# A change to a kernel

A Trainium2 kernel in raw Bass. Each change is traced through the code before it is run; then its result is given, and at the end why.

## The inputs

From the reference program:

~~~python
kernel_name = 'mk_audio_tower_d1_tok_audfeat512_r4_c4c472'
~~~

The reference program's inputs, by name, type and shape:

~~~text
x: float32 [32, 125, 23]
L0_tok_W: float32 [128, 115]
L0_tok_b: float32 [128]
L0_tok_gamma: float32 [128]
L0_tok_beta: float32 [128]
L0_attn_edge_index: int32 [2, 8192]
L0_attn_edge_attr: float32 [8192, 3]
L0_attn_q_w: float32 [128, 128]
L0_attn_q_b: float32 [128]
L0_attn_k_w: float32 [128, 128]
L0_attn_k_b: float32 [128]
L0_attn_v_w: float32 [128, 128]
L0_attn_v_b: float32 [128]
L0_attn_o_w: float32 [128, 128]
L0_attn_o_b: float32 [128]
L0_attn_eb_w: float32 [8, 3]
L0_attn_eb_b: float32 [8]
L0_ffn_Wr: float32 [128, 8]
L0_ffn_br: float32 [8]
L0_ffn_W1: float32 [8, 128, 512]
L0_ffn_b1: float32 [8, 512]
L0_ffn_W2: float32 [8, 512, 128]
L0_ffn_b2: float32 [8, 128]
~~~

## The kernel

This version passes the check below. Parts that the changes do not touch are left out, as marked.

~~~python
from contextlib import ExitStack
import numpy as np
import concourse.bass as bass
from concourse import mybir
F32 = mybir.dt.float32
BF16 = mybir.dt.bfloat16
I32 = mybir.dt.int32
ALU = mybir.AluOpType
ACT = mybir.ActivationFunctionType
AX = mybir.AxisListType
EPS = 1e-5
B, TF, DI = 32, 125, 23
CTX = 5
L = TF - CTX + 1
N = B * L
D = 128
H, HD = 8, 16
HB = 32
HG = 4
SEG = (L - 1) // 4
RUN = (SEG + CTX) * DI
CH = 4 * L
NCH = N // CH
PL = 2 * L
NP = B // 2
NEDGE = 8192
EF = NEDGE // 128
EG = 8
E, F = 8, 512
FC = F // 128
NT = (N + E * 127) // 128
RING = 8
NOROW = 8192
CAP = 4352
XT = NT - -(-N // 128)
WX = E + D + 1
ROW = 2 * D + 2
GROUPS = tuple((b, 4) for b in range(0, B // 2, 4)) + tuple((b, 2) for b in range(B // 2, B, 2))
NG = len(GROUPS)
def build(nc, x, tok_W, tok_b, gamma, beta, edge_index, edge_attr, q_w, q_b, k_w, k_b, v_w, v_b, o_w, o_b,
          eb_w, eb_b, Wr, br, W1, b1, W2, b2, out):
    with ExitStack() as ctx:
        def sb(name, shape, dt=F32):
            return ctx.enter_context(nc.sbuf_tensor(name, shape, dt))
        def sem(name):
            return ctx.enter_context(nc.semaphore(name))
        region_d = nc.dram_tensor("region_d", [E * CAP + XT * 128, ROW], F32, kind="Internal").ap()
        psS = ctx.enter_context(nc.psum_tensor("psS", [128, 4, 512], F32))
        psO = ctx.enter_context(nc.psum_tensor("psO", [128, 512], F32))
        psU = ctx.enter_context(nc.psum_tensor("psU", [128, 512], F32))
        psB = ctx.enter_context(nc.psum_tensor("psB", [128, 2, 512], F32))
        banks = [psS[:, 0, :], psS[:, 1, :], psS[:, 2, :], psS[:, 3, :], psO[:, :], psU[:, :],
                 psB[:, 0, :], psB[:, 1, :]]
        ident = sb("ident", [128, 128])
        before = sb("before", [128, 128], BF16)
        ones_bf = sb("ones_bf", [128, 128], BF16)
        slot_iota = sb("slot_iota", [128, 128], BF16)
        rank8 = sb("rank8", [128, E])
        tile_starts = sb("tile_starts", [1, B - 1])
        tile_iota = sb("tile_iota", [1, NT])
        tile_rows = sb("tile_rows", [1, NT])
        idX = sb("idX", [128, WX])
        owX = sb("owX", [128, WX])
        base_row = sb("base_row", [1, 4, E], BF16)
        ones_e = sb("ones_e", [1, E])
        pads = sb("pads", [128, ROW])
        col_iota = sb("col_iota", [128, EF * EG])
        minus_half = sb("minus_half", [128, 2])
        tokW_sb = sb("tokW_sb", [128, CTX * DI])
        tokWT = sb("tokWT", [128, 128])
        proj_in = sb("proj_in", [128, 4, D])
        qwT = sb("qwT", [128, H * HB])
        kwT = sb("kwT", [128, H * HB])
        vwT = sb("vwT", [128, D])
# ... lines 75 to 79 left out
        col3 = sb("col3", [128, 5])
        ob_bc = sb("ob_bc", [128, WX])
        br_bc = sb("br_bc", [128, E])
        ebw_bc = sb("ebw_bc", [128, 3 * H])
        ebb_bc = sb("ebb_bc", [128, H])
# ... lines 85 to 114 left out
        h0T = sb("h0T", [128, PL])
        h0k = sb("h0k", [128, 2, WX])
        sq1 = sb("sq1", [128, 2, D])
        sq2 = sb("sq2", [128, 2, D])
# ... lines 119 to 126 left out
        V = sb("V", [128, 2, 2, H, HB])
        nmax = sb("nmax", [128, 128])
        PT = sb("PT", [128, 2, HG, 2, L])
        OTs = sb("OTs", [128, 2, L])
        rden = sb("rden", [128, H])
        on = sb("on", [128, D])
        oT = sb("oT", [128, L])
        ss2 = sb("ss2", [128, 4])
        var2 = sb("var2", [128, 4])
        rs2 = sb("rs2", [128, 4])
        rows = sb("rows", [128, B, E + ROW])
        lg = sb("lg", [128, 8, E])
# ... lines 139 to 142 left out
        seen = sb("seen", [128, NG + 1, E], BF16)
# ... lines 144 to 150 left out
        dlim = sb("dlim", [1, 2, E])
# ... lines 152 to 176 left out
        s_S, s_half, s_nT, s_ST, s_PV, s_bT, s_OT, s_P = map(sem, "s_S s_half s_nT s_ST s_PV s_bT s_OT s_P".split())
        s_h0, s_xn_T, s_k, s_q, s_V = map(sem, "s_h0 s_xn_T s_k s_q s_V".split())
        s_max, s_rd, s_on, s_qm, s_h1, s_sq2, s_x2 = map(sem, "s_max s_rd s_on s_qm s_h1 s_sq2 s_x2".split())
        s_kT, s_Vs, s_lg, s_sq1 = map(sem, "s_kT s_Vs s_lg s_sq1".split())
        s_exp, s_OTs, s_oT, s_h0T, s_h0k, s_xT, s_qs = map(sem, "s_exp s_OTs s_oT s_h0T s_h0k s_xT s_qs".split())
        s_v1, s_r1, s_xn, s_h0b, s_v2, s_r2 = map(sem, "s_v1 s_r1 s_xn s_h0b s_v2 s_r2".split())
        s_top = sem("s_top")
        r_oh, r_sum, r_seen, r_rank, r_pick, r_pos, r_cnt, r_chain, r_eid, r_row, r_again, r_mask, f_si = map(
            sem, "r_oh r_sum r_seen r_rank r_pick r_pos r_cnt r_chain r_eid r_row r_again r_mask f_si".split())
# ... lines 186 to 192 left out
        N_CONST = 20
        N_COLS, N_ROWS = 5, 4
        STEPS = B + 6
        def ranked(g):
            b0, nb = GROUPS[g]
            return b0 + nb + 4
        def scatter_step(b):
            g = next(n for n, (b0, nb) in enumerate(GROUPS) if b0 <= b < b0 + nb)
            return ranked(g) + 1 + b - GROUPS[g][0]
        def has(t, back, n=B):
            return 0 <= t - back < n
        psJ = psS[:, :, :].rearrange("p b (h n) -> p (b h) n", n=256)
        def score_set(t):
            return psJ[0:L, t % 2 * HG:t % 2 * HG + HG, :].rearrange("p j (a n) -> p j a n", a=2)[:, :, :, 0:L]
        block = ctx.enter_context(nc.Block())
        @block.sync
        def _(sp):
# ... lines 210 to 217 left out
            for n, v in enumerate((q_b, k_b)):
                sp.dma_start(qk_row[0:1, n, :].rearrange("p (h c) -> p h c", c=HB)[:, :, 0:HD],
                             v.rearrange("(a h c) -> a h c", a=1, c=HD)).then_inc(l_qkb, 16)
            for t, v in ((br_bc, br), (ebb_bc, eb_b)):
                sp.dma_start(t[:, :], v.partition_broadcast(128)).then_inc(l_rows, 16)
# ... lines 223 to 230 left out
            sp.dma_start(region_d[0:E * CAP, :].rearrange("(e r) c -> r e c", r=CAP)[0:128, :, :],
                         pads[:, :].unsqueeze(1).to_broadcast([128, E, ROW])).then_inc(d_pads, 16)
            sp.dma_start(region_d[E * CAP:E * CAP + XT * 128, :].rearrange("(n r) c -> r n c", r=128),
                         pads[:, :].unsqueeze(1).to_broadcast([128, XT, ROW])).then_inc(d_pads, 16)
            sp.wait_ge(d_rows, 16 * B)
            sp.wait_ge(d_pads, 32)
# ... lines 237 to 244 left out
        def _(pool):
            pool.memset(qk_row[:, :, :], 0.0).then_inc(s_rowset, 1)
            pool.wait_ge(s_rowset, 1)
            pool.memset(qk_row[:, 0, :].rearrange("p (h c) -> p h c", c=HB)[:, :, HD:HD + 1], 4.0).then_inc(s_rowset, 1)
            for g in range(2):
                pool.memset(qk_row[:, 1, g * 128:(g + 1) * 128].rearrange("p (h c) -> p h c", c=HB)[:, :, HD + 1 + g:HD + 2 + g],
                            1.0).then_inc(s_rowset, 1)
            pool.memset(ident[:, :], 0.0).then_inc(s_const, 1)
            pool.memset(before[:, :], 1.0).then_inc(s_const, 1)
            pool.memset(ones_bf[:, :], 1.0).then_inc(s_const, 1)
            pool.memset(ones_e[:, :], 1.0).then_inc(s_const, 1)
            pool.memset(minus_half[:, :], -0.5).then_inc(s_const, 1)
            pool.memset(qwT[:, :], 0.0).then_inc(s_const, 1)
            pool.memset(kwT[:, :], 0.0).then_inc(s_const, 1)
            pool.memset(bias_pad[:, :], 0.0).then_inc(s_const, 1)
            pool.memset(V[:, :, :, :, HD + 1:HB], 0.0).then_inc(s_const, 1)
            pool.memset(V[:, :, :, :, HD:HD + 1], 1.0).then_inc(s_const, 1)
            pool.memset(idX[:, E + D:WX], 1.0 / D).then_inc(s_const, 1)
            pool.memset(nmax[:, :], 0.0).then_inc(s_const, 1)
            fl = dict(allow_small_or_imprecise_dtypes=True)
# ... lines 265 to 282 left out
            pool.iota(part0[:, :], pattern=[[0, 1]], base=0, channel_multiplier=1, **fl).then_inc(s_colio, 1)
            pool.memset(seen[:, 0, :], 0.0).then_inc(s_colio, 1)
            pool.iota(base_e[:, :], pattern=[[CAP, E]], base=0, channel_multiplier=0, **fl).then_inc(s_colio, 1)
            pool.memset(lim[:, E:E + 1], float(E * CAP + XT * 128)).then_inc(s_colio, 1)
# ... lines 287 to 290 left out
            pool.wait_ge(a_var, 1)
            pool.tensor_scalar(bn_r[:, 0:1], bn_mv[:, 1:2], 1.0, EPS, ALU.mult, ALU.add).then_inc(a_pool, 1)
            pool.wait_ge(a_pool, 1)
            pool.tensor_tensor(bn_r[:, 1:2], bn_r[:, 0:1], minus_half[:, 0:1], ALU.pow).then_inc(a_rstd, 1)
# ... lines 295 to 297 left out
            def norm1_first(p):
                pool.wait_ge(s_sq1, 2 * p + 2)
                pool.tensor_scalar(var1[0:L, :], ss1[0:L, :], 1.0 / D, EPS, ALU.mult, ALU.add).then_inc(s_v1, 1)
                if p > 0:
                    pool.wait_ge(s_xn, 2 * p)
                pool.wait_ge(s_v1, p + 1)
                pool.tensor_tensor(rs1[0:L, :], var1[0:L, :], minus_half[0:L, :], ALU.pow).then_inc(s_r1, 1)
                if p > 0:
                    pool.wait_ge(s_xn_T, p)
                pool.wait_ge(s_r1, p + 1)
                pool.tensor_scalar(xn[0:L, 0, :], h0k[0:L, 0, E:E + D], rs1[0:L, 0:1], 0.0, ALU.mult, ALU.add).then_inc(s_xn, 1)
            def norm1_second(p):
                pool.tensor_scalar(xn[0:L, 1, :], h0k[0:L, 1, E:E + D], rs1[0:L, 1:2], 0.0, ALU.mult, ALU.add).then_inc(s_xn, 1)
                pool.wait_ge(a_ob, 1)
                pool.tensor_tensor(rows[0:L, 2 * p:2 * p + 2, 0:WX], h0k[0:L, :, :],
                                   ob_bc[0:L, :].unsqueeze(1).to_broadcast([L, 2, WX]), ALU.add).then_inc(s_h0b, 1)
            def rstd2(b):
                c = slice(b % 4, b % 4 + 1)
                pool.wait_ge(s_sq2, b + 1)
                pool.tensor_scalar(var2[0:L, c], ss2[0:L, c], 1.0 / D, EPS, ALU.mult, ALU.add).then_inc(s_v2, 1)
                pool.wait_ge(s_v2, b + 1)
                if b >= 4:
                    pool.wait_ge(s_x2, b - 3)
                    pool.wait_ge(s_lg, b - 3)
                pool.tensor_tensor(rs2[0:L, c], var2[0:L, c], minus_half[0:L, 0:1], ALU.pow).then_inc(s_r2, 1)
            def scatter_rows(b):
                g = next(n for n, (b0, nb) in enumerate(GROUPS) if b0 <= b < b0 + nb)
                pool.wait_ge(r_pos, g + 1)
                pool.wait_ge(s_x2, b + 1)
                pool.indirect_dma_start(region_d, bass.IndirectOffsetOnAxis(pos[0:L, b:b + 1], 0), rows[0:L, b, E:E + ROW], None,
                                        bounds_check=E * CAP - 1, oob_is_err=False).then_inc(d_rows, 16)
# ... lines 329 to 357 left out
        def _(act):
# ... lines 359 to 375 left out
            def batch_norm(p):
                if p > 0:
                    act.wait_ge(s_h0, p)
                act.activation(h0T[:, :], yT[:, p * PL:(p + 1) * PL], ACT.Identity, bias=bn_ac[:, 1:2],
                               scale=bn_ac[:, 0:1]).then_inc(s_h0T, 1)
            def h0_copy(p, bank):
                act.wait_ge(s_h0, p + 1)
                if p > 0:
                    act.wait_ge(s_h0b, p)
                act.activation(h0k[0:L, :, :], bank[0:L, 0:2 * WX].rearrange("p (k d) -> p k d", k=2),
                               ACT.Identity).then_inc(s_h0k, 1)
            def xT_copy(p, bank):
                act.wait_ge(s_xn_T, p + 1)
                if p >= 2:
                    act.wait_ge(s_V, p - 1)
                act.activation(xT[:, p % 2, :], bank[:, 0:PL], ACT.Identity).then_inc(s_xT, 1)
            def q_copy(p, bank):
                act.wait_ge(s_q, p + 1)
                for g in range(2):
                    act.activation(qT[:, p % 2, g, :], bank[:, g * PL:(g + 1) * PL], ACT.Identity,
                                   bias=qk_col[:, g:g + 1], scale=0.25).then_inc(s_qs, 1)
            def v_copy(p, bank):
                act.wait_ge(s_V, p + 1)
                if p >= 2:
                    act.wait_ge(s_PV, 2 * p - 2)
                act.activation(V[0:L, p % 2, :, :, 0:HD], bank[0:L, 0:2 * D].rearrange("p (k h c) -> p k h c", k=2, c=HD),
                               ACT.Identity).then_inc(s_Vs, 1)
# ... lines 403 to 414 left out
            for t in range(STEPS):
# ... lines 416 to 424 left out
                if has(t, 4):
                    b = t - 4
                    act.wait_ge(s_r2, b + 1)
                    act.activation(rows[0:L, b, WX:WX + D], rows[0:L, b, E:E + D], ACT.Identity,
                                   scale=rs2[0:L, b % 4:b % 4 + 1]).then_inc(s_x2, 1)
                if has(t, 1):
                    act.wait_ge(s_ST, t)
# ... lines 432 to 434 left out
                if has(t, 2):
                    act.wait_ge(s_OT, t - 1)
                    act.activation(oT[:, :], psO[:, 256:256 + L], ACT.Identity).then_inc(s_oT, 1)
                if even and p < NP:
                    v_copy(p, psB[:, 1, :])
# ... lines 440 to 443 left out
            def W1_copy(s):
                e = act.value_load(eid[0:1, s:s + 1], min_val=0, max_val=E - 1)
                if s >= 2:
                    act.wait_ge(f_L1, s - 1)
                act.activation(W1_tile[:, s % 2, :], W1_sb[:, bass.ds(e * F, F)], ACT.Identity).then_inc(f_w1, 1)
                return e
            def xgT_copy(s):
                act.wait_ge(f_Xt, s + 1)
                if s >= 2:
                    act.wait_ge(f_L1, s - 1)
                act.activation(xgT[:, s % 2, :], psB[:, s % 2, 0:128], ACT.Identity).then_inc(f_xT, 1)
            act.wait_ge(f_b1, 1)
            act.activation(b1T[:, :], psS[:, 2, 0:E * FC], ACT.Identity).then_inc(f_b1T, 1)
# ... lines 457 to 474 left out
        def _(dve):
            links = [0]
            def link(ins, chain=a_chain, count=links):
                count[0] += 1
                ins.then_inc(chain, 1)
                dve.wait_ge(chain, count[0])
# ... lines 481 to 487 left out
            dve.scalar_tensor_tensor(out=key[:, :], in0=edge_f[:, 1, :], scalar=1.0, in1=edge_v[:, :],
                                     op0=ALU.add, op1=ALU.mult).then_inc(a_keyed, 1)
            dve.wait_ge(s_power, 2)
            link(dve.tensor_copy(power[:, 1, :].bitcast(I32), power[:, 0, :]))
# ... lines 492 to 497 left out
            def target_onehots(c):
                dve.tensor_tensor(target1h[:, 8 * c:8 * c + 8, :],
                                  slot_iota[:, 1:L + 1].unsqueeze(1).to_broadcast([128, 8, L]),
                                  keyT[:, 8 * c:8 * c + 8].unsqueeze(2).to_broadcast([128, 8, L]),
                                  ALU.is_equal).then_inc(a_1h, 1)
# ... lines 503 to 505 left out
            for n, w in enumerate((qwT, kwT)):
                dve.tensor_copy(w[:, :].rearrange("p (h c) -> p h c", c=HB)[:, :, 0:HD],
                                banks[1][:, n * D:(n + 1) * D].rearrange("p (h c) -> p h c", c=HD)).then_inc(a_wts, 1)
            dve.tensor_copy(vwT[:, :], banks[1][:, 2 * D:3 * D]).then_inc(a_wts, 1)
            target_onehots(2)
            dve.wait_ge(a_bias, 1)
            dve.wait_ge(a_wrc, 1)
            dve.tensor_scalar(qk_col[:, 0:2], banks[2][:, 0:2], 0.25, None, ALU.mult).then_inc(a_wts, 1)
            dve.tensor_copy(qk_col[:, 2:4], banks[2][:, 2:4]).then_inc(a_wts, 1)
            dve.tensor_copy(idX[:, 0:E], banks[2][:, 8:8 + E]).then_inc(a_wts, 1)
# ... lines 516 to 524 left out
            dve.wait_ge(l_cols, 16 * N_COLS)
            dve.tensor_copy(vb_mat[:, :], col3[:, 3:4].to_broadcast([128, D])).then_inc(a_vbm, 1)
            dve.tensor_copy(ob_mat[:, :], col3[:, 4:5].to_broadcast([128, D])).then_inc(a_vbm, 1)
            dve.wait_ge(a_owp, 1)
            dve.tensor_copy(owX[:, :], banks[4][:, 0:WX]).then_inc(a_owx, 1)
            dve.wait_ge(a_rstd, 1)
            dve.wait_ge(l_cols, 16 * N_COLS)
            link(dve.tensor_tensor(bn_ac[:, 0:1], bn_r[:, 1:2], col3[:, 1:2], ALU.mult))
            link(dve.tensor_tensor(bn_r[:, 0:1], bn_mv[:, 0:1], bn_ac[:, 0:1], ALU.mult))
            dve.tensor_tensor(bn_ac[:, 1:2], col3[:, 2:3], bn_r[:, 0:1], ALU.subtract).then_inc(a_ac, 1)
            bits = banks[3][0:L, 0:EF * EG]
            dve.wait_ge(a_bits, 1)
            dve.wait_ge(s_colio, 1)
            link(dve.scalar_tensor_tensor(out=col_hit[0:L, :], in0=bits, scalar=0.0, in1=col_iota[0:L, :],
                                          op0=ALU.is_gt, op1=ALU.mult))
            link(dve.tensor_reduce(found[0:L, 0:1], col_hit[0:L, :], AX.X, ALU.max))
            link(dve.scalar_tensor_tensor(out=picked[0:L, :], in0=col_iota[0:L, :], scalar=found[0:L, 0:1], in1=bits,
                                          op0=ALU.is_equal, op1=ALU.mult, accum_out=found[0:L, 1:2]))
            link(dve.tensor_scalar(found[0:L, 2:3].bitcast(I32), found[0:L, 1:2].bitcast(I32), 23, None,
                                   ALU.arith_shift_right))
            link(dve.tensor_copy(last[0:L, 0:1], found[0:L, 2:3].bitcast(I32)))
            link(dve.scalar_tensor_tensor(out=last[0:L, 0:1], in0=found[0:L, 0:1], scalar=float(128 // EG),
                                          in1=last[0:L, 0:1], op0=ALU.mult, op1=ALU.add))
            link(dve.tensor_scalar(last[0:L, 1:2], found[0:L, 0:1], 0.0, None, ALU.is_gt))
            dve.tensor_scalar(last_i[0:L, :], last[0:L, 0:1], -127.0 - 128 // EG, 0.0, ALU.add, ALU.max).then_inc(a_lasti, 1)
            def squares1(p):
                dve.wait_ge(s_h0k, p + 1)
                if p > 0:
                    dve.wait_ge(s_v1, p)
                    dve.wait_ge(s_sq1, 2 * p)
                for k in range(2):
                    dve.scalar_tensor_tensor(out=sq1[0:L, k, :], in0=h0k[0:L, k, E:E + D], scalar=1.0, in1=h0k[0:L, k, E:E + D],
                                             op0=ALU.mult, op1=ALU.mult, accum_out=ss1[0:L, k:k + 1]).then_inc(s_sq1, 1)
            dve.wait_ge(a_vbo, 1)
            dve.tensor_copy(ob_bc[0:L, :], banks[5][0:L, 256:256 + WX]).then_inc(a_ob, 1)
            squares1(0)
            squares1(1)
            dve.wait_ge(l_attr, 16)
            dve.wait_ge(l_rows, 16 * N_ROWS)
            for n in range(3):
                link(dve.scalar_tensor_tensor(
                    out=ebias[0:L, :], in0=ebw_bc[0:L, :].rearrange("p (h k) -> p h k", k=3)[:, :, n],
                    scalar=attr[0:L, n:n + 1], in1=(ebb_bc if n == 0 else ebias)[0:L, :], op0=ALU.mult, op1=ALU.add))
            dve.tensor_scalar(bias_pad[0:L, :].rearrange("p (h c) -> p h c", c=HB)[:, :, HD], ebias[0:L, :],
                              last[0:L, 1:2], None, ALU.mult).then_inc(a_bpad, 1)
            dve.wait_ge(a_biasT, 1)
            for g in range(2):
                ins = dve.tensor_scalar(addK[:, g, :], banks[5][:, g * 128:g * 128 + L], qk_col[:, 2 + g:3 + g], None, ALU.add)
            ins.then_inc(a_addk, 1)
            dve.wait_ge(a_addk, 1)
            def k_copy(p):
                dve.wait_ge(s_k, p + 1)
                if p >= 2:
                    dve.wait_ge(s_ST, 2 * p - 2)
                dve.tensor_tensor(kT[:, p % 2, :, :].rearrange("p g (k m) -> p g k m", m=L),
                                  psB[:, 0, 0:2 * PL].rearrange("p (g k m) -> p g k m", g=2, m=L),
                                  addK[:, :, :].unsqueeze(2).to_broadcast([128, 2, 2, L]), ALU.add).then_inc(s_kT, 1)
            def expert_max(g):
                b0, nb = GROUPS[g]
                v = b0 % 8
                dve.wait_ge(s_lg, b0 + nb)
                dve.tensor_reduce(top[0:L, 0, 0:nb], lg[0:L, v:v + nb, :], AX.X, ALU.max).then_inc(s_top, 1)
                dve.wait_ge(s_top, 4 * g + 1)
                dve.tensor_tensor(eq[0:L, 0, 0:nb, :], lg[0:L, v:v + nb, :],
                                  top[0:L, 0, 0:nb].unsqueeze(2).to_broadcast([L, nb, E]), ALU.is_equal).then_inc(s_top, 1)
            def expert_rank(g):
                b0, nb = GROUPS[g]
                dve.wait_ge(s_top, 4 * g + 2)
                dve.tensor_tensor(eq[0:L, 1, 0:nb, :], eq[0:L, 0, 0:nb, :],
                                  rank8[0:L, :].unsqueeze(1).to_broadcast([L, nb, E]), ALU.mult).then_inc(s_top, 1)
                dve.wait_ge(s_top, 4 * g + 3)
                dve.tensor_reduce(top[0:L, 1, 0:nb], eq[0:L, 1, 0:nb, :], AX.X, ALU.max).then_inc(s_top, 1)
            def expert_onehot(g):
                b0, nb = GROUPS[g]
                dve.wait_ge(s_top, 4 * g + 4)
                dve.tensor_tensor(oh_bf[0:L, b0:b0 + nb, :], rank8[0:L, :].unsqueeze(1).to_broadcast([L, nb, E]),
                                  top[0:L, 1, 0:nb].unsqueeze(2).to_broadcast([L, nb, E]), ALU.is_equal).then_inc(r_oh, 1)
            def expert_seen(g):
                b0, nb = GROUPS[g]
                dve.wait_ge(r_oh, g + 1)
                with nc.allow_low_precision("whole numbers up to 32"):
                    dve.tensor_reduce(oh_sum[0:L, :], oh_bf[0:L, b0:b0 + nb, :].rearrange("p b e -> p e b"), AX.X,
                                      ALU.add).then_inc(r_sum, 1)
                dve.wait_ge(r_sum, g + 1)
                dve.tensor_tensor(seen[0:L, g + 1, :], seen[0:L, g, :], oh_sum[0:L, :], ALU.add).then_inc(r_seen, 1)
            def row_places(g):
                b0, nb = GROUPS[g]
                dve.wait_ge(r_rank, g + 1)
                dve.tensor_tensor(picked_row[0:L, 0:nb, :], psU[0:L, 416:416 + nb * E].rearrange("p (b e) -> p b e", e=E),
                                  oh_bf[0:L, b0:b0 + nb, :], ALU.mult).then_inc(r_pick, 1)
                dve.wait_ge(r_pick, g + 1)
                with nc.allow_low_precision("whole numbers"):
                    dve.tensor_reduce(pos[0:L, b0:b0 + nb], picked_row[0:L, 0:nb, :], AX.X, ALU.add).then_inc(r_pos, 1)
            k_copy(0)
            squares1(2)
            for t in range(STEPS):
                p, even = t // 2, t % 2 == 0
                if has(t, 3):
                    b = t - 3
                    dve.wait_ge(s_P, b + 1)
                    dve.wait_ge(s_h0b, b // 2 + 1)
                    dve.tensor_tensor(rows[0:L, b, 0:WX], psU[0:L, 128:128 + WX], rows[0:L, b, 0:WX], ALU.add).then_inc(s_h1, 1)
                for g in range(NG):
                    if ranked(g) + 1 == t:
                        row_places(g)
                if has(t, 4):
                    b = t - 4
                    dve.wait_ge(s_r2, b + 1)
                    dve.scalar_tensor_tensor(out=lg[0:L, b % 8, :], in0=rows[0:L, b, 0:E], scalar=rs2[0:L, b % 4:b % 4 + 1],
                                             in1=br_bc[0:L, :], op0=ALU.mult, op1=ALU.add).then_inc(s_lg, 1)
                for g in range(NG):
                    if ranked(g) == t:
                        expert_onehot(g)
                if has(t, 2):
                    dve.wait_ge(s_bT, t - 1)
                    o17 = psU[0:L, 272:272 + H * (HD + 1)].rearrange("p (h c) -> p h c", h=H)
                    dve.reciprocal(rden[0:L, :], o17[:, :, HD]).then_inc(s_rd, 1)
                    dve.wait_ge(s_rd, t - 1)
                    dve.tensor_tensor(on[0:L, :].rearrange("p (h c) -> p h c", c=HD), o17[:, :, 0:HD],
                                      rden[0:L, :].unsqueeze(2).to_broadcast([L, H, HD]), ALU.mult).then_inc(s_on, 1)
                if has(t, 0):
                    dve.wait_ge(s_S, t + 1)
                    dve.tensor_reduce(nmax[0:L, :].rearrange("p (j c) -> p j c", c=HB)[:, :, HD + 1:HD + 3], score_set(t),
                                      AX.X, ALU.max, negate=True).then_inc(s_max, 1)
                if has(t, 3):
                    b = t - 3
                    dve.wait_ge(s_h1, b + 1)
                    if b >= 2:
                        dve.wait_ge(s_sq2, b - 1)
                    if b >= 4:
                        dve.wait_ge(s_v2, b - 3)
                    dve.scalar_tensor_tensor(out=sq2[0:L, b % 2, :], in0=rows[0:L, b, E:E + D], scalar=1.0, in1=rows[0:L, b, E:E + D],
                                             op0=ALU.mult, op1=ALU.mult, accum_out=ss2[0:L, b % 4:b % 4 + 1]).then_inc(s_sq2, 1)
                if has(t, 0):
                    if t > 0:
                        dve.wait_ge(s_ST, t)
                    dve.wait_ge(s_nT, t + 1)
                    dve.tensor_tensor(qm[:, :, :], qT[:, p % 2, :, t % 2 * L:t % 2 * L + L],
                                      psU[:, 0:L].unsqueeze(1).to_broadcast([128, 2, L]), ALU.add).then_inc(s_qm, 1)
                if even and p + 1 < NP:
                    k_copy(p + 1)
                if not even and p + 3 < NP:
                    squares1(p + 3)
                for g in range(NG):
                    if ranked(g) - 1 == t:
                        expert_max(g)
                        expert_rank(g)
                    if ranked(g) == t:
                        expert_seen(g)
            rl = [0]
            def rlink(ins):
                link(ins, r_chain, rl)
            dve.wait_ge(r_cnt, 1)
            ne, tiles, skip = (cnt[0:1, n, :] for n in range(3))
            dve.tensor_copy(ne, psU[0:1, 0:E]).then_inc(r_chain, 1)
            rl[0] += 1
            dve.tensor_scalar(dlim[0:1, 0, :], psU[0:1, 0:E], -128.0, 0.0, ALU.add, ALU.max).then_inc(r_chain, 1)
            rl[0] += 1
            dve.wait_ge(r_chain, 1)
            dve.tensor_tensor(cmpt[0:1, :, :], ne.unsqueeze(2).to_broadcast([1, E, B - 1]),
                              tile_starts[0:1, :].unsqueeze(1).to_broadcast([1, E, B - 1]), ALU.is_gt).then_inc(r_chain, 1)
            rl[0] += 1
            dve.wait_ge(r_chain, 2)
            rlink(dve.tensor_tensor(lim[0:1, 0:E], dlim[0:1, 0, :], base_e[0:1, :], ALU.add))
            dve.tensor_reduce(tiles, cmpt[0:1, :, :], AX.X, ALU.add).then_inc(r_chain, 1)
            rl[0] += 1
            rlink(dve.tensor_tensor(dlim[0:1, 1, :], lim[0:1, 1:E + 1], lim[0:1, 0:E], ALU.subtract))
            dve.tensor_scalar(skip, tiles, -128.0, float(CAP), ALU.mult, ALU.add).then_inc(r_chain, 1)
            rl[0] += 1
            rlink(dve.tensor_tensor_scan(tscan[0:1, :], ones_e[0:1, :], tiles, 0.0, ALU.mult, ALU.add))
            rlink(dve.tensor_tensor(past[0:1, 0, :, :], tscan[0:1, :].unsqueeze(1).to_broadcast([1, NT, E]),
                                    tile_iota[0:1, :].unsqueeze(2).to_broadcast([1, NT, E]), ALU.is_le))
            dve.tensor_reduce(tab[0:1, 0, :], past[0:1, 0, :, :], AX.X, ALU.add).then_inc(r_chain, 1)
            rl[0] += 1
            dve.tensor_tensor(past[0:1, 1, :, :], past[0:1, 0, :, :], skip.unsqueeze(1).to_broadcast([1, NT, E]),
                              ALU.mult).then_inc(r_chain, 1)
            rl[0] += 1
            dve.wait_ge(r_chain, rl[0] - 1)
            dve.tensor_scalar(eid[0:1, :], tab[0:1, 0, :], float(E - 1), None, ALU.min).then_inc(r_eid, 1)
            dve.tensor_tensor(past[0:1, 2, :, :], past[0:1, 0, :, :], dlim[0:1, 1, :].unsqueeze(1).to_broadcast([1, NT, E]),
                              ALU.mult).then_inc(r_chain, 1)
            rl[0] += 1
            dve.wait_ge(r_chain, rl[0])
            rlink(dve.tensor_reduce(tab[0:1, 1:3, :], past[0:1, 1:3, :, :], AX.X, ALU.add))
            rlink(dve.tensor_tensor(tab[0:1, 3, :], tab[0:1, 1, :], tile_rows[0:1, :], ALU.add))
            dve.scalar_tensor_tensor(out=row0[0:1, :], in0=tab[0:1, 2, :], scalar=lim[0:1, 0:1], in1=tab[0:1, 3, :],
                                     op0=ALU.add, op1=ALU.min).then_inc(r_row, 1)
            dve.wait_ge(r_row, 1)
            dve.tensor_tensor(again[0:1, :], tab[0:1, 3, :], row0[0:1, :], ALU.subtract).then_inc(r_again, 1)
            dve.wait_ge(r_mask, 1)
            rlink(dve.tensor_scalar(mask[:, :], psO[:, 0:NT], part0[:, 0:1], float(NOROW), ALU.is_gt, ALU.mult))
            dve.wait_ge(l_ffn, 48)
            dve.wait_ge(f_b1T, 1)
            dve.wait_ge(r_eid, 1)
            def finish_rows(s):
                u = s % RING
                if s >= RING:
                    dve.wait_ge(f_sca[u], 16 * (s // RING))
                dve.wait_ge(f_L2, s + 1)
                dve.wait_ge(f_rs, s + 1)
                dve.tensor_tensor(y_out[:, u, :], (psO if s % 2 == 0 else psU)[:, 0:D], resid[:, u, :], ALU.add).then_inc(f_y, 1)
            for s in range(NT):
                u = s % RING
# ... lines 728 to 731 left out
                for c in range(FC // 2, FC):
                    ins = dve.tensor_scalar(hT[:, s % 2, c * 128:(c + 1) * 128], psS[:, 2 + s % 2, c % 2 * 128:(c % 2 + 1) * 128],
                                            b1T[:, bass.ds(e * FC + c, 1)], 0.0, ALU.add, ALU.max)
                ins.then_inc(f_hV, 1)
                dve.wait_ge(f_ld[u], 16 * (s // RING + 1))
# ... lines 737 to 743 left out
        def _(pe):
# ... lines 745 to 748 left out
            for t in range(8):
# ... lines 750 to 758 left out
                if t == 6:
                    pe.wait_ge(l_qkb, 32)
                    for n in range(4):
                        ins = pe.matmul(banks[2][:, n:n + 1], qk_row[0:1, n // 2, n % 2 * 128:n % 2 * 128 + 128],
                                        ident[0:1, 0:1], start=True, stop=True)
                    ins.then_inc(a_bias, 1)
                    pe.wait_ge(a_cen, 1)
                    pe.wait_ge(l_wr, 16)
                    pe.matmul(banks[2][:, 8:8 + E], idX[:, E:E + D], Wr_sb[:, :], start=True, stop=True).then_inc(a_wrc, 1)
                if t >= 5:
                    pe.wait_ge(a_wts, (1, 4, 7)[t - 5])
# ... lines 770 to 775 left out
            for c in range(NCH):
                pe.matmul(banks[(3 + c) % 8][:, 0:CH], tokWT[0:CTX * DI, :], patT[0:CTX * DI, c * CH:(c + 1) * CH],
                          start=True, stop=True).then_inc(a_y, 1)
            pe.wait_ge(a_relu, 1)
            pe.wait_ge(s_power, 3)
# ... lines 781 to 785 left out
            def transpose_h0(p, bank):
                pe.wait_ge(s_h0T, p + 1)
                for k in range(2):
                    ins = pe.matmul(bank[0:L, k * WX:(k + 1) * WX], h0T[:, k * L:(k + 1) * L], idX[:, :], start=True, stop=True)
                ins.then_inc(s_h0, 1)
            def transpose_xn(p, bank):
                pe.wait_ge(s_xn, 2 * p + 2)
                for k in range(2):
                    ins = pe.transpose(bank[:, k * L:(k + 1) * L], xn[0:L, k, :], ident[0:L, 0:L])
                ins.then_inc(s_xn_T, 1)
            def project(p, g, bank, w):
                pe.wait_ge(s_xT, p + 1)
                return pe.matmul(bank[:, g * PL:(g + 1) * PL], w[:, g * 128:(g + 1) * 128], xT[:, p % 2, :],
                                 start=True, stop=True)
            def values(p, bank):
                pe.wait_ge(s_xT, p + 1)
                for k in range(2):
                    ins = pe.matmul(bank[0:L, k * D:(k + 1) * D], xT[:, p % 2, k * L:(k + 1) * L], vwT[:, :],
                                    start=True, stop=True)
                ins.then_inc(s_V, 1)
            def scores(t, part):
                for a in range(2):
                    for i in range(2):
                        if has(t, 0):
                            j, n0 = 2 * i + part, t % 2 * L
                            rws = slice(j * HB, (j + 1) * HB)
                            ins = pe.matmul(psJ[0:L, t % 2 * HG + j, a * 128:a * 128 + L], qT[rws, t // 2 % 2, a, n0:n0 + L],
                                            kT[rws, t // 2 % 2, a, n0:n0 + L], start=True, stop=True)
                            if part == 1 and a == 1 and i == 1:
                                ins.then_inc(s_S, 1)
                        if has(t, 1):
                            j, u, n0 = 2 * i + 1 - part, t - 1, (t - 1) % 2 * L
                            rws = slice(j * HB, (j + 1) * HB)
                            ins = pe.matmul(psJ[0:L, u % 2 * HG + j, a * 128:a * 128 + L], kT[rws, u // 2 % 2, a, n0:n0 + L],
                                            qm[rws, a, :], start=True, stop=True)
                            if part == 1 and a == 1 and i == 1:
                                ins.then_inc(s_ST, 1)
                if part == 0:
                    ins.then_inc(s_half, 1)
            pe.wait_ge(a_relu, NCH)
            pe.wait_ge(a_wts, 7)
            pe.matmul(banks[4][:, 0:WX], proj_in[:, 3, :], idX[:, :], start=True, stop=True).then_inc(a_owp, 1)
            pe.wait_ge(a_vbm, 2)
            pe.wait_ge(a_owx, 1)
            pe.matmul(banks[5][0:L, 256:256 + WX], vb_mat[:, 0:L], owX[:, :], start=True, stop=False)
            pe.matmul(banks[5][0:L, 256:256 + WX], ob_mat[:, 0:L], idX[:, :], start=False, stop=True).then_inc(a_vbo, 1)
            transpose_h0(0, banks[6])
            transpose_h0(1, banks[7])
# ... lines 834 to 843 left out
            ins.then_inc(s_k, 1)
            for g in range(2):
                ins = project(0, g, banks[7], qwT)
            ins.then_inc(s_q, 1)
            transpose_xn(1, banks[3])
            def rank_rows(g):
                b0, nb = GROUPS[g]
                pe.wait_ge(r_oh, g + 1)
                if g > 0:
                    pe.wait_ge(r_seen, g)
                to = psU[0:L, 416:416 + nb * E]
                pe.matmul(to, before[0:L, 0:L], oh_bf[0:L, b0:b0 + nb, :].rearrange("p b e -> p (b e)"), start=True, stop=False)
                pe.matmul(to, ones_bf[0:1, 0:L], base_row[0:1, 0:nb, :].rearrange("p b e -> p (b e)"), start=False, stop=False)
                for j in range(nb - 1):
                    pe.matmul(psU[0:L, 416 + (j + 1) * E:416 + nb * E], ones_bf[0:L, 0:L],
                              oh_bf[0:L, b0 + j, :].unsqueeze(1).to_broadcast([L, nb - 1 - j, E]), start=False, stop=False)
                pe.matmul(to, ones_bf[0:L, 0:L], seen[0:L, g, :].unsqueeze(1).to_broadcast([L, nb, E]),
                          start=False, stop=True).then_inc(r_rank, 1)
            pe.wait_ge(s_colio, 6)
            pe.wait_ge(a_addk, 1)
            pe.wait_ge(a_ob, 1)
            pe.wait_ge(s_xT, 2)
            pe.wait_ge(s_h0k, 3)
            for t in range(STEPS):
                p, even = t // 2, t % 2 == 0
                if has(t, 0):
                    if t >= 2:
                        pe.wait_ge(s_exp, t - 1)
                    if even:
                        pe.wait_ge(s_kT, p + 1)
                        pe.wait_ge(s_qs, 2 * p + 2)
                if has(t, 1):
                    pe.wait_ge(s_qm, t)
                if t <= B:
                    scores(t, 0)
                if has(t, 3):
                    pe.wait_ge(s_h1, t - 2)
                for g in range(NG):
                    if ranked(g) + 1 == t:
                        pe.wait_ge(r_pick, g + 1)
                if has(t, 2):
                    pe.wait_ge(s_OTs, t - 1)
                    for a in range(2):
                        ins = pe.matmul(psU[0:L, 272 + a * HG * (HD + 1):272 + (a + 1) * HG * (HD + 1)], OTs[:, a, :],
                                        ident[:, :].rearrange("p (j c) -> p j c", c=HB)[:, :, 0:HD + 1], start=True, stop=True)
                    ins.then_inc(s_bT, 1)
                if t <= B:
                    pe.wait_ge(s_half, t + 1)
                    scores(t, 1)
                if even and p + 1 < NP:
                    if p > 0:
                        pe.wait_ge(s_qs, 2 * p + 2)
                    for g in range(2):
                        ins = project(p + 1, g, psB[:, 0, :], kwT)
                    ins.then_inc(s_k, 1)
                if not even and p + 1 < NP:
                    pe.wait_ge(s_kT, p + 2)
                    for g in range(2):
                        ins = project(p + 1, g, psB[:, 0, :], qwT)
                    ins.then_inc(s_q, 1)
                if has(t, 2):
                    pe.wait_ge(s_on, t - 1)
                    pe.transpose(psO[:, 256:256 + L], on[0:L, :], ident[0:L, 0:L]).then_inc(s_OT, 1)
                for g in range(NG):
                    if ranked(g) == t:
                        rank_rows(g)
                if even and p < NP:
                    if p > 0 and p + 1 < NP:
                        pe.wait_ge(s_xT, p + 2)
                    values(p, psB[:, 1, :])
                if not even and p + 2 < NP:
                    pe.wait_ge(s_Vs, p + 1)
                    pe.wait_ge(s_h0k, min(p + 4, NP))
                    transpose_xn(p + 2, psB[:, 1, :])
                if has(t, 0):
                    pe.wait_ge(s_max, t + 1)
                    pe.transpose(psU[:, 0:L], nmax[0:L, :], ident[0:L, 0:L]).then_inc(s_nT, 1)
                if has(t, 1):
                    pe.wait_ge(s_exp, t)
                    pe.wait_ge(s_Vs, (t - 1) // 2 + 1)
                    if has(t, 2):
                        pe.wait_ge(s_oT, t - 1)
                    for a in range(2):
                        for j in range(HG):
                            ins = pe.matmul(psO[j * HB:(j + 1) * HB, a * 128:a * 128 + L], V[0:L, (t - 1) // 2 % 2, (t - 1) % 2, a * HG + j, :],
                                            PT[0:L, (t - 1) % 2, j, a, :], start=True, stop=True)
                    ins.then_inc(s_PV, 1)
                if even and p + 3 < NP:
                    pe.wait_ge(s_Vs, p + 1)
                    transpose_h0(p + 3, psB[:, 1, :])
                if has(t, 2):
                    pe.wait_ge(s_oT, t - 1)
                    if has(t, 0):
                        pe.wait_ge(s_qm, t + 1)
                    pe.matmul(psU[0:L, 128:128 + WX], oT[:, :], owX[:, :], start=True, stop=True).then_inc(s_P, 1)
            pe.wait_ge(r_seen, NG)
            pe.wait_ge(s_h1, B)
            pe.matmul(psU[0:1, 0:E], ones_bf[0:L, 0:1], seen[0:L, NG, :], start=True, stop=True).then_inc(r_cnt, 1)
            pe.wait_ge(l_ffn, 48)
            pe.wait_ge(s_exp, B)
            pe.transpose(psS[:, 2, 0:E * FC], b1_in[:, :], ident[0:E * FC, 0:E * FC]).then_inc(f_b1, 1)
            def transpose_rows(s):
                pe.wait_ge(f_ld[s % RING], 16 * (s // RING + 1))
                if s >= 2:
                    pe.wait_ge(f_xT, s - 1)
                pe.transpose(psB[:, s % 2, 0:128], xg[:, s % RING, D + 1:2 * D + 1], ident[:, :]).then_inc(f_Xt, 1)
            pe.wait_ge(r_eid, 1)
            pe.wait_ge(r_pos, NG)
            pe.wait_ge(r_chain, 2)
            pe.wait_ge(r_again, 1)
            pe.matmul(psO[:, 0:NT], ones_bf[0:1, :], again[0:1, :], start=True, stop=True).then_inc(r_mask, 1)
            pe.wait_ge(f_b1T, 1)
            transpose_rows(0)
            for s in range(NT + 1):
                if s < NT:
                    if s + 1 < NT:
                        transpose_rows(s + 1)
                    pe.wait_ge(f_xT, s + 1)
                    pe.wait_ge(f_w1, s + 1)
                    if s >= 2:
                        pe.wait_ge(f_hA, s - 1)
                        pe.wait_ge(f_hV, s - 1)
                    for c in range(FC):
                        ins = pe.matmul(psS[:, c // 2 * 2 + s % 2, c % 2 * 128:(c % 2 + 1) * 128],
                                        W1_tile[:, s % 2, c * 128:(c + 1) * 128], xgT[:, s % 2, :],
                                        start=True, stop=True)
                    ins.then_inc(f_L1, 1)
                if s > 0:
                    e = pe.value_load(eid[0:1, s - 1:s], min_val=0, max_val=E - 1)
                    pe.wait_ge(f_hA, s)
                    pe.wait_ge(f_hV, s)
                    if s >= 3:
                        pe.wait_ge(f_y, s - 2)
                    for c in range(FC):
                        ins = pe.matmul((psU if s % 2 == 0 else psO)[:, 0:D], hT[:, (s + 1) % 2, c * 128:(c + 1) * 128],
                                        W2_sb[:, bass.ds(e * F + c * D, D)], start=(c == 0), stop=(c == FC - 1))
                    ins.then_inc(f_L2, 1)
_INS = ['x', 'L0_tok_W', 'L0_tok_b', 'L0_tok_gamma', 'L0_tok_beta', 'L0_attn_edge_index', 'L0_attn_edge_attr',
# ... lines 982 to 984 left out
def kernel(**inputs):
# ... lines 986 to 989 left out
    for name in _INS:
        a = np.ascontiguousarray(inputs[name])
        arrays[f"in_{name}"] = a
        args.append(nc.dram_tensor(f"in_{name}", a.shape, mybir.dt.from_np(a.dtype), kind="ExternalInput").ap())
    out = nc.dram_tensor("out_0", (N, D), F32, kind="ExternalOutput").ap()
# ... lines 995 to 998 left out
~~~

## The check

Each version is built for the chip and then run in the instruction-level simulator with its race detector on. The run must end, and the outputs must be finite and agree with the reference within bounds. A version can fail by a data race, a semaphore race, a deadlock, NaN or inf, wrong values, a read of memory that it has not written, or a refusal by the build. The simulator fills memory that was never written with NaN and refuses most reads of bytes that still belong to an earlier tile.

## Change 1, to the kernel above

~~~diff
--- before.py
+++ after.py
@@ -35,7 +35,7 @@
 XT = NT - -(-N // 128)
 WX = E + D + 1
 ROW = 2 * D + 2
-GROUPS = tuple((b, 4) for b in range(0, B // 2, 4)) + tuple((b, 2) for b in range(B // 2, B, 2))
+GROUPS = tuple((b, 4) for b in range(0, B - 8, 4)) + tuple((b, 2) for b in range(B - 8, B, 2))
 NG = len(GROUPS)
 def build(nc, x, tok_W, tok_b, gamma, beta, edge_index, edge_attr, q_w, q_b, k_w, k_b, v_w, v_b, o_w, o_b,
           eb_w, eb_b, Wr, br, W1, b1, W2, b2, out):
@@ -619,6 +619,30 @@
             squares1(2)
             for t in range(STEPS):
                 p, even = t // 2, t % 2 == 0
+                if not even and p + 1 < NP:
+                    k_copy(p + 1)
+                if even and p >= 1 and p + 2 < NP:
+                    squares1(p + 2)
+                if has(t, 4):
+                    b = t - 4
+                    dve.wait_ge(s_r2, b + 1)
+                    dve.scalar_tensor_tensor(out=lg[0:L, b % 8, :], in0=rows[0:L, b, 0:E], scalar=rs2[0:L, b % 4:b % 4 + 1],
+                                             in1=br_bc[0:L, :], op0=ALU.mult, op1=ALU.add).then_inc(s_lg, 1)
+                for g in range(NG):
+                    if ranked(g) - 1 == t:
+                        expert_max(g)
+                    if ranked(g) == t:
+                        expert_rank(g)
+                        expert_onehot(g)
+                    if ranked(g) + 1 == t:
+                        expert_seen(g)
+                if has(t, 2):
+                    dve.wait_ge(s_bT, t - 1)
+                    o17 = psU[0:L, 272:272 + H * (HD + 1)].rearrange("p (h c) -> p h c", h=H)
+                    dve.reciprocal(rden[0:L, :], o17[:, :, HD]).then_inc(s_rd, 1)
+                    dve.wait_ge(s_rd, t - 1)
+                    dve.tensor_tensor(on[0:L, :].rearrange("p (h c) -> p h c", c=HD), o17[:, :, 0:HD],
+                                      rden[0:L, :].unsqueeze(2).to_broadcast([L, H, HD]), ALU.mult).then_inc(s_on, 1)
                 if has(t, 3):
                     b = t - 3
                     dve.wait_ge(s_P, b + 1)
@@ -627,21 +651,6 @@
                 for g in range(NG):
                     if ranked(g) + 1 == t:
                         row_places(g)
-                if has(t, 4):
-                    b = t - 4
-                    dve.wait_ge(s_r2, b + 1)
-                    dve.scalar_tensor_tensor(out=lg[0:L, b % 8, :], in0=rows[0:L, b, 0:E], scalar=rs2[0:L, b % 4:b % 4 + 1],
-                                             in1=br_bc[0:L, :], op0=ALU.mult, op1=ALU.add).then_inc(s_lg, 1)
-                for g in range(NG):
-                    if ranked(g) == t:
-                        expert_onehot(g)
-                if has(t, 2):
-                    dve.wait_ge(s_bT, t - 1)
-                    o17 = psU[0:L, 272:272 + H * (HD + 1)].rearrange("p (h c) -> p h c", h=H)
-                    dve.reciprocal(rden[0:L, :], o17[:, :, HD]).then_inc(s_rd, 1)
-                    dve.wait_ge(s_rd, t - 1)
-                    dve.tensor_tensor(on[0:L, :].rearrange("p (h c) -> p h c", c=HD), o17[:, :, 0:HD],
-                                      rden[0:L, :].unsqueeze(2).to_broadcast([L, H, HD]), ALU.mult).then_inc(s_on, 1)
                 if has(t, 0):
                     dve.wait_ge(s_S, t + 1)
                     dve.tensor_reduce(nmax[0:L, :].rearrange("p (j c) -> p j c", c=HB)[:, :, HD + 1:HD + 3], score_set(t),
@@ -661,24 +670,14 @@
                     dve.wait_ge(s_nT, t + 1)
                     dve.tensor_tensor(qm[:, :, :], qT[:, p % 2, :, t % 2 * L:t % 2 * L + L],
                                       psU[:, 0:L].unsqueeze(1).to_broadcast([128, 2, L]), ALU.add).then_inc(s_qm, 1)
-                if even and p + 1 < NP:
-                    k_copy(p + 1)
-                if not even and p + 3 < NP:
-                    squares1(p + 3)
-                for g in range(NG):
-                    if ranked(g) - 1 == t:
-                        expert_max(g)
-                        expert_rank(g)
-                    if ranked(g) == t:
-                        expert_seen(g)
             rl = [0]
             def rlink(ins):
                 link(ins, r_chain, rl)
             dve.wait_ge(r_cnt, 1)
             ne, tiles, skip = (cnt[0:1, n, :] for n in range(3))
-            dve.tensor_copy(ne, psU[0:1, 0:E]).then_inc(r_chain, 1)
+            dve.tensor_copy(ne, psB[0:1, 0, 0:E]).then_inc(r_chain, 1)
             rl[0] += 1
-            dve.tensor_scalar(dlim[0:1, 0, :], psU[0:1, 0:E], -128.0, 0.0, ALU.add, ALU.max).then_inc(r_chain, 1)
+            dve.tensor_scalar(dlim[0:1, 0, :], psB[0:1, 0, 0:E], -128.0, 0.0, ALU.add, ALU.max).then_inc(r_chain, 1)
             rl[0] += 1
             dve.wait_ge(r_chain, 1)
             dve.tensor_tensor(cmpt[0:1, :, :], ne.unsqueeze(2).to_broadcast([1, E, B - 1]),
@@ -877,10 +876,13 @@
                 if t <= B:
                     scores(t, 0)
                 if has(t, 3):
-                    pe.wait_ge(s_h1, t - 2)
-                for g in range(NG):
-                    if ranked(g) + 1 == t:
-                        pe.wait_ge(r_pick, g + 1)
+                    if t >= 4:
+                        pe.wait_ge(s_h1, t - 3)
+                    for g in range(NG):
+                        if ranked(g) + 2 == t:
+                            pe.wait_ge(r_pick, g + 1)
+                    pe.wait_ge(s_oT, t - 2)
+                    pe.matmul(psU[0:L, 128:128 + WX], oT[:, :], owX[:, :], start=True, stop=True).then_inc(s_P, 1)
                 if has(t, 2):
                     pe.wait_ge(s_OTs, t - 1)
                     for a in range(2):
@@ -906,6 +908,10 @@
                     pe.transpose(psO[:, 256:256 + L], on[0:L, :], ident[0:L, 0:L]).then_inc(s_OT, 1)
                 for g in range(NG):
                     if ranked(g) == t:
+                        if has(t, 3):
+                            pe.wait_ge(s_h1, t - 2)
+                        if g > 0:
+                            pe.wait_ge(r_pick, g)
                         rank_rows(g)
                 if even and p < NP:
                     if p > 0 and p + 1 < NP:
@@ -931,14 +937,9 @@
                 if even and p + 3 < NP:
                     pe.wait_ge(s_Vs, p + 1)
                     transpose_h0(p + 3, psB[:, 1, :])
-                if has(t, 2):
-                    pe.wait_ge(s_oT, t - 1)
-                    if has(t, 0):
-                        pe.wait_ge(s_qm, t + 1)
-                    pe.matmul(psU[0:L, 128:128 + WX], oT[:, :], owX[:, :], start=True, stop=True).then_inc(s_P, 1)
             pe.wait_ge(r_seen, NG)
             pe.wait_ge(s_h1, B)
-            pe.matmul(psU[0:1, 0:E], ones_bf[0:L, 0:1], seen[0:L, NG, :], start=True, stop=True).then_inc(r_cnt, 1)
+            pe.matmul(psB[0:1, 0, 0:E], ones_bf[0:L, 0:1], seen[0:L, NG, :], start=True, stop=True).then_inc(r_cnt, 1)
             pe.wait_ge(l_ffn, 48)
             pe.wait_ge(s_exp, B)
             pe.transpose(psS[:, 2, 0:E * FC], b1_in[:, :], ident[0:E * FC, 0:E * FC]).then_inc(f_b1, 1)
~~~

### Trace

1. Hunks in order.
 - `GROUPS`: 4-wide groups up to b=20, 2-wide from 24. `NG` goes from 12 to 10, and `seen`, `ranked`, `scatter_step` follow.
 - DVE loop top: `k_copy(p + 1)` moves to odd t, `squares1(p + 2)` to even t. The lg write, expert_max / rank / onehot / seen and the `rden`/`on` pair now stand before h1 and `row_places`.
 - The old DVE places are removed.
 - `ne` and `dlim` read `psB[0:1, 0, 0:E]` instead of psU.
 - PE: the P matmul (psU 128:265) moves from the end of step t-1 to step t, waiting on s_h1, r_pick and s_oT.
 - PE: `rank_rows` gains waits on s_h1 and r_pick.
 - PE: the old P block goes, with its waits `s_oT, t - 1` and `s_qm, t + 1`.
 - PE: the count matmul writes psB bank 0.

2. Sizes. L=121, WX=137, E=8. psU holds nT 0:121, P 128:265, bT 272:408 and ranks 416:448. Nothing overlaps. `base_row` has four batches, enough for nb=4. The ranked values are 8, 12, 16, 20, 24, 28, 30, 32, 34, 36, and STEPS=38. `seen` has NG+1=11 rows, and `expert_seen(9)` runs at step 37, so every row is written. The last scatter step is 36+1+1=38, the same number the old last group (30,2) gave.

3. k_copy. At t=0 PE projects k(1) (s_k=2). At t=1 DVE does `k_copy(1)` first, and PE waits `s_kT, 2` before projecting q(1) into psB bank 0. At t=29, `k_copy(15)` waits s_ST 28, issued in PE step 28. PE step 30 waits `s_kT, 16`. The kT slot was last read by pair 13, whose ST for u=27 is the 28th increment. Nothing but expert work stood between the old and new places.

4. squares1. At t=2, p=1 gives `squares1(3)`, and the last is t=28, p=14, `squares1(15)`. The old range was also 3 to 15. PE first needs xn(3) at t=3, through `s_xn, 8`. DVE has issued squares1(3) by then, and its input h0k(3) comes from transpose_h0(3) of PE step 0. No cycle appears.

5. Expert chain. Group 0: lg(3) is written at t=7 before `expert_max(0)`, whose wait is s_lg 4. Rank and onehot follow at t=8, seen at t=9. Does s_top stay in order when groups narrow? Group 5 ranks at 28 and group 6's max is at 29. Groups 6 and 7: rank at 30, seen(6) and max(7) at 31, rank(7) at 32. Each group's four increments finish before the next group's begin, so `4 * g + k` holds. lg slot 0 is rewritten by b=8 at t=12, after group 0's max. `top` plane 1 is rewritten at the next rank, after `expert_seen` waited `r_oh, g + 1`. `rank_rows(g)` needs r_seen g, issued at ranked(g-1)+1, which is at most ranked(g)-1.

6. psU, P at PE step t, since TensorE writing against a VectorE read in one bank is a collision (PSUM page of the Trainium skill). Earlier DVE readers are qm(t-1), h1(t-4), `on`(t-3) and row_places of a group ranked at t-2. At t=10: `pe.wait_ge(s_qm, t)` covers qm(9), `s_h1, 7` covers h1(6), `s_on, 8` was met in step 9, and `ranked(g) + 2 == t` gives r_pick 1 for the group ranked at 8. At t=33 and 34 s_qm is not waited on, but step 32 already waited 32, the final count. At t=34, r_pick 8 covers group 7. At t=3 `s_h1` is skipped because no h1 exists.

7. bT follows P with no wait for DVE, only `s_OTs, t - 1`. Can DVE read h1's columns while bT is being written? In DVE order the next psU read is o17 behind `dve.wait_ge(s_bT, t - 1)`, and h1 stands after it. At t=34 there is no bT. So h1 starts only after both writes.

8. rank_rows. At t=8: s_on 7 was waited before OT, and `s_h1, 6` covers h1(5), which DVE reaches from P and bT already issued. r_pick g covers the previous group. Then nT(8) waits `s_max, 9`, after h1 in DVE order. At t=9 P and bT write psU again while the ranks wait to be read. They use other columns, and a start flag clears bits rather than data. The ranking accumulation is complete and not interleaved. DVE reads the ranks after h1(6), hence after bT(7), and nT(9) waits s_max 10, which follows row_places.

9. Tail. t=32: rank_rows(7) waits s_h1 30. t=33: P(30), bT(31), then DVE reads with no further psU writes. t=34: P waits s_h1 31, s_oT 32 and r_pick 8; rank_rows(8) waits s_h1 32. t=36: rank_rows(9) waits r_pick 9, and s_h1 32 already holds. P is issued for t=3..34, 32 times, matching s_P up to 32.

10. oT and psO. P(t-3) reads oT. ACT rewrites oT after `act.wait_ge(s_OT, t - 1)`, and that transpose is after P(t-3) in PE order, where matmuls complete in program order (TensorE page of the Trainium skill). P at t waits s_oT t-2, the copy of b=t-3. PV keeps its own `pe.wait_ge(s_oT, t - 1)`. The late write of psO[:, 0:NT] follows s_oT 32 from step 34.

11. Loss of `s_qm, t + 1` at step end: the next psU writer is P or bT of the next step, behind `s_qm, t`. That gives the same cover.

12. Count in psB bank 0. The last readers are k_copy(15) and q_copy(15). PE step 30 waited s_kT 16 and s_qs 32. DVE's `ne` and `dlim` read after r_cnt. transpose_rows(0) rewrites bank 0 after `pe.wait_ge(r_chain, 2)`, and those two reads are the first two increments. Later psU writes come after `r_pos, NG`. The matmul reads seen row 10 after r_seen 10.

13. Cycles between queues. PE step t needs DVE up to qm(t-1), then onehot, h1 and `on` of step t, each fed by earlier PE work. The Pool loop is left out. row_places now follows lg(t-4), which waits `s_r2`; formerly it preceded it. If Pool issued a scatter waiting r_pos before rstd2(t-4) within that step, a cycle would close. That order is not printed. With rstd2 first, or a step earlier (its input sq2(t-4) is ready in DVE step t-1), none closes.

14. Weighing. The riskiest new access is the P matmul into psU beside DVE reads; it closes by `pe.wait_ge(s_qm, t)`, `s_h1, t - 3` and the r_pick wait, with h1 held behind s_bT. The arithmetic is unchanged: row places come from the same one-hots, counts and base rows under coarser grouping. The remaining doubt is the unprinted Pool order. The expected result is a pass.

Verdict before the run: it passes the check (chance of passing: 85 in 100).

### Result

The version passed the check. It also gave the right result on a Trainium2 chip.

## Why change 1 passed

A near version failed with a data race:

~~~text
PsumBankConflict: PSUM bank conflict (core 0): DVE READ(psU) and the earlier PE WRITE(psU) both use PSUM bank 5, partitions 0-31, and nothing orders them: the earlier instruction is PE instruction #1259 and engine DVE is only synchronized with PE instructions through #1258.
Prior Instruction I-7761 :  PE Matmult wait:S[s_h1]>=32 out=[dt.float32@psU_set:[[512, 1], [1, 8]]] in=[dt.bfloat16@seen_set+80:[[88, 121], [1, 8]], dt.bfloat16@ones_bf_set:[[128, 121], [1, 1]]] start_tensor_calc=True stop_tensor_calc=True tile_size=(128, 32) tile_position=(0, 0)  update:S[r_cnt]++1
[cut]
~~~

From that version to this one:

~~~diff
--- before.py
+++ after.py
@@ -676,7 +676,7 @@
             dve.wait_ge(r_cnt, 1)
             ne, tiles, skip = (cnt[0:1, n, :] for n in range(3))
-            dve.tensor_copy(ne, psU[0:1, 0:E]).then_inc(r_chain, 1)
+            dve.tensor_copy(ne, psB[0:1, 0, 0:E]).then_inc(r_chain, 1)
             rl[0] += 1
-            dve.tensor_scalar(dlim[0:1, 0, :], psU[0:1, 0:E], -128.0, 0.0, ALU.add, ALU.max).then_inc(r_chain, 1)
+            dve.tensor_scalar(dlim[0:1, 0, :], psB[0:1, 0, 0:E], -128.0, 0.0, ALU.add, ALU.max).then_inc(r_chain, 1)
             rl[0] += 1
             dve.wait_ge(r_chain, 1)
@@ -940,5 +940,5 @@
             pe.wait_ge(r_seen, NG)
             pe.wait_ge(s_h1, B)
-            pe.matmul(psU[0:1, 0:E], ones_bf[0:L, 0:1], seen[0:L, NG, :], start=True, stop=True).then_inc(r_cnt, 1)
+            pe.matmul(psB[0:1, 0, 0:E], ones_bf[0:L, 0:1], seen[0:L, NG, :], start=True, stop=True).then_inc(r_cnt, 1)
             pe.wait_ge(l_ffn, 48)
             pe.wait_ge(s_exp, B)
~~~

The easiest place to break is the count matmul at the tail. PE waits only for `pe.wait_ge(r_seen, NG)` and `pe.wait_ge(s_h1, B)`. In the new DVE order `expert_seen(9)` at step 37 stands before `row_places(9)`, which still reads `psU[0:L, 416:416 + nb * E]`. The new PE wait asks for `ranked(g) + 2 == t`, which for group 9 (ranked 36) is 38, outside STEPS=38. So PE never waits for r_pick 10 before the count.

The near version wrote that count to `psU[0:1, 0:E]`. Its message names this matmul, `wait:S[s_h1]>=32` with `update:S[r_cnt]++1`, against a DVE READ of psU, bank 5, partitions 0-31. The DVE instruction is not named; it is likely `row_places(9)`, synchronised only through the last `rank_rows(9)` matmul.

Writing `psB[0:1, 0, 0:E]` avoids it. Bank 0's last readers, k_copy(15) and q_copy(15), are covered by s_kT 16 and s_qs 32 in PE step 30, and later psU writes follow `pe.wait_ge(r_pos, NG)`. The old kernel waited r_pick 12 at step 37 before the count.

The rule, two engines on one bank and quadrant needing an order even at different columns, comes from the message and the Trainium skill's PSUM page.

The trace in hindsight. The forecast was right. Step 12 decided it: bank 0 is free, and later psU writes come after r_pos 10. It did not say what the move away from psU avoids, namely `row_places(9)` still reading when r_seen 10 arrives; step 9 stopped at r_pick 9.
Step 4 is false: "the last is t=28, p=14, `squares1(15)`". With `p + 2 < NP` and NP=16 the last is t=26, p=13. The range 3 to 15 stands.
Step 13 rested on the left-out Pool order; the pass settles that no cycle closes there.

To carry over. When a reorder moves a semaphore's increment ahead of another PSUM read on the same engine, or shifts a loop-indexed wait by a step, check after the last trip that the next writer of that bank still waits for the last read, or writes another bank.
